# A change to a kernel

A Trainium2 kernel in raw Bass. Each change is traced through the code before it is run; then its result is given, and at the end why.

## The inputs

From the reference program:

~~~python
kernel_name = 'mk_sandwich_d1_jaxref_r4_4d6cee'
~~~

The reference program's inputs, by name, type and shape:

~~~text
L0_attn_x: float32 [8, 512, 256]
L0_attn_norm_w: float32 [256]
L0_attn_norm_b: float32 [256]
L0_attn_in_w: float32 [1024, 256]
L0_attn_in_b: float32 [1024]
L0_attn_conv_w: float32 [512, 1, 4]
L0_attn_conv_b: float32 [512]
L0_attn_xproj_w: float32 [33, 512]
L0_attn_A_log: float32 [16]
L0_attn_D: float32 [512]
L0_attn_out_w: float32 [256, 512]
L0_attn_out_b: float32 [256]
L0_ffn_n1_w: float32 [256]
L0_ffn_n2_w: float32 [256]
L0_ffn_wq: float32 [256, 256]
L0_ffn_wk: float32 [256, 256]
L0_ffn_wv: float32 [256, 256]
L0_ffn_wo: float32 [256, 256]
L0_ffn_qn_w: float32 [16]
L0_ffn_kn_w: float32 [16]
L0_ffn_gate_w: float32 [4, 256]
L0_ffn_e0_up: float32 [512, 256]
L0_ffn_e0_down: float32 [256, 512]
L0_ffn_e1_w1: float32 [512, 256]
L0_ffn_e1_w2: float32 [512, 256]
L0_ffn_e1_down: float32 [256, 512]
L0_ffn_e2_l1: float32 [512, 256]
L0_ffn_e2_l2: float32 [512, 512]
L0_ffn_e2_l3: float32 [512, 512]
L0_ffn_e2_l4: float32 [256, 512]
L0_ffn_e3_down: float32 [256, 256]
L0_ffn_e3_up: float32 [512, 256]
L0_ffn_e3_out: float32 [256, 512]
~~~

## The kernel

This version passes the check below. Parts that the changes do not touch are left out, as marked.

~~~python
from contextlib import ExitStack
import concourse.bass as bass
from concourse import mybir
F32 = mybir.dt.float32
F32R = mybir.dt.float32r
BF16 = mybir.dt.bfloat16
U32 = mybir.dt.uint32
I32 = mybir.dt.int32
ACT = mybir.ActivationFunctionType
ALU = mybir.AluOpType
AX = mybir.AxisListType
P = 128
# ... lines 13 to 15 left out
class Links:
    def __init__(self, eng, sem, per):
        self.eng, self.sem, self.per, self.base, self.k = eng, sem, per, 0, 0
# ... lines 19 to 21 left out
    def __call__(self, ins):
        self.k += 1
        ins.then_inc(self.sem, 1)
        self.eng.wait_ge(self.sem, self.base + self.k)
class Banks:
# ... lines 27 to 34 left out
    def at(self, use):
# ... lines 36 to 53 left out
    def now_full(self, ins, use):
        ins.then_inc(self.full[self.at(use)[0]], 1)
    def now_moved(self, ins, use):
        ins.then_inc(self.moved[self.at(use)[0]], 1)
# ... lines 58 to 69 left out
def alone(eng, passed):
    eng.sem_inc(passed, 1)
def one(b):
    return slice(b, b + 1) if isinstance(b, int) else bass.ds(b, 1)
def of_batch(t, b):
    return t[b] if isinstance(b, int) else t[bass.ds(b, 1)].rearrange("b p i d -> (b p) i d")
def mixer_attention_experts(nc, d, scratch, out):
    B, T, D = d["x"].shape
    NT = T // P
    KC = D // P
    DI = d["out_w"].shape[1] * P
    IC = DI // P
    HD = 16
# ... lines 83 to 86 left out
    ZM = 64
    DO = D - ZM
    SR = 96
    SLOTS = 4
    PTS = 20
    UNITS = 5
    x_dram, out_dram = (t.rearrange("b (i p) d -> b p i d", p=P) for t in (d["x"], out))
    x1_dram, xr_dram = (t.rearrange("b (i p) d -> b p i d", p=P) for t in scratch[0:2])
    q_dram, k_dram = scratch[2:4]
    with ExitStack() as ctx:
        def sem(name):
            return ctx.enter_context(nc.semaphore(name))
        def psum(name):
            return ctx.enter_context(nc.psum_tensor(name, [P, T], F32))
        banks = [psum(f"bank{i}") for i in range(8)]
        with ExitStack() as first:
            def sb(name, shape, dt=F32):
                return first.enter_context(nc.sbuf_tensor(name, shape, dt))
# ... lines 105 to 109 left out
            win_h, win_l = sb("win_h", [P, KC, 2 * DI], F32R), sb("win_l", [P, KC, 2 * DI], F32R)
            wqkv_h, wqkv_l = sb("wqkv_h", [P, KC, 3 * D], F32R), sb("wqkv_l", [P, KC, 3 * D], F32R)
            wout = sb("wout", [P, IC, D])
            wo = sb("wo", [P, KC, DO])
            wgate = sb("wgate", [P, IC, P])
            gate_col = sb("gate_col", [P, IC])
            vecs = sb("vecs", [P, d["vecs"].shape[1]])
            at = {}
# ... lines 118 to 122 left out
            b_in = sb("b_in", [P, 2 * IC])
            d2 = sb("d2", [P, IC])
            out_b = sb("out_b", [P, D])
# ... lines 126 to 129 left out
            xi = sb("xi", [P, IC, T + 3])
# ... lines 131 to 146 left out
            qS, kS = sb("qS", [P, SLOTS, 2, T], F32R), sb("kS", [P, SLOTS, 2, T], F32R)
# ... lines 148 to 151 left out
            oTs = sb("oTs", [P, T])
            rc = sb("rc", [P, NT, 4])
            otok = sb("otok", [P, NT, D])
            oT = sb("oT", [P, KC, T])
            w_stage = pt[:, 0:8, :].rearrange("p s t -> p (s t)")
            win_f = w_stage[:, 0:KC * 2 * DI].rearrange("p (k n) -> p k n", k=KC)
            wqkv_f = w_stage[:, KC * 2 * DI:KC * 2 * DI + KC * 3 * D].rearrange("p (k n) -> p k n", k=KC)
            wc = pt[:, 8:8 + IC * HD // T + 1, :].rearrange("p s t -> p (s t)")[:, 0:IC * HD].rearrange("p (c d) -> p c d", c=IC)
            MT = 1
            FRONT = {"zt": [0, 0], "in": [2, 3, 4, 5, 6, 7, 8, 9], "ht": [12, 12], "gate": [15],
                     "qk": [14, 14, 14, 16], "v": [26, 27, 28, 29], "qt": [22, 22, 24, 24], "out": [18, 20]}
            ODD = {"pv-": [2], "ot-": [4], "t-": [7, 9], "wo-": [12, 17], "pv": [14, 25, 34], "ot": [22, 28, 38],
                   "mt": [UNITS * p + MT for p in range(NPAIR)]}
            SILU, Y, STATS_OUT, X1, HZ, STATS, NORM = 13, 16, 23, 25, 32, 34, 37
            GUESS, NEWTON, SCALE = 17, (18, 18), 19
            def due(table, name, slot):
                return [i for i, s in enumerate(table[name]) if s == slot]
            def in_order(table):
                return [f"{name}{i}" for slot in range(NPAIR * UNITS) for name in table for i in due(table, name, slot)]
            f_order, o_order = in_order(FRONT), in_order(ODD)
            fb = Banks(banks[0:3], [sem(f"front_full{i}") for i in range(3)],
                       [sem(f"front_moved{i}") for i in range(3)], f_order)
            ob = Banks(banks[3:4], [sem("o_full")], [sem("o_moved")], o_order)
# ... lines 175 to 182 stand in the diff
                sem(n) for n in ("conv_done", "silu_done", "p_ready", "y_ready"))
            ub_ready, x1_ready, xin_ready, hz_ready = sem("ub_ready"), sem("x1_ready"), sem("xin_ready"), sem("hz_ready")
            h_hi, sq_summed, qk_normed, qk_hi = sem("h_hi"), sem("sq_summed"), sem("qk_normed"), sem("qk_hi")
            qk_out = [sem("qk_out0"), sem("qk_out1")]
            v_placed = sem("v_placed")
            stacked = [sem(f"stacked{i}") for i in range(SLOTS)]
            nm_ready = sem("nm_ready")
            rows = [sem("rows0"), sem("rows1")]
            o_sums, res_loaded, xr_stored = sem("o_sums"), sem("res_loaded"), sem("xr_stored")
            dve_mix, dve_qk, dve_pre = sem("dve_mix"), sem("dve_qk"), sem("dve_pre")
            pool_mix, pool_pre = sem("pool_mix"), sem("pool_pre")
            pool_x, pool_u, dve_x = sem("pool_x"), sem("pool_u"), sem("dve_x")
            passed = sem("passed")
# ... lines 196 to 207 left out
            for n, unit in enumerate(ST_UNITS):
# ... lines 209 to 225 left out
            def has_next(b):
                return not isinstance(b, int) or b < B - 1
            def is_first(b):
                return isinstance(b, int) and b == 0
# ... lines 230 to 239 stand in the diff
                            alone(sp, passed)
                            for part in range(2):
                                if c < 2:
                                    dst = q_dram[one(b), :, part, :, c, :].rearrange("b r d t -> (b r) d t")
                                else:
                                    dst = k_dram[one(b), :, :, part, c - 2, :].rearrange("b r d t -> (b r) d t")
                                sp.dma_start(dst, qkT[:, c % 2, part, :].bitcast(F32)).then_inc(qk_out[c % 2], 16)
                    def stack(b, pair):
                        s = pair % SLOTS
                        if pair == 0:
                            sp.wait_ge(qk_out[0], 64 * b + 64)
                            sp.wait_ge(qk_out[1], 64 * b + 64)
                            alone(sp, passed)
                        if pair >= SLOTS or not is_first(b):
                            sp.wait_ge(st_full, b * PU + (pair - SLOTS + 1) * UNITS)
                            alone(sp, passed)
                        q = q_dram[one(b), pair].rearrange("b l d h t -> (b l d) (h t)").unsqueeze(1)
                        k = k_dram[one(b), pair].rearrange("b d l h t -> b (d l) (h t)")
                        sp.dma_start(qS[0:4 * HD, s, :, :].bitcast(F32), q.to_broadcast([2 * HD, 2, 2 * T])).then_inc(stacked[s], 16)
                        sp.dma_start(kS[0:4 * HD, s, :, :].bitcast(F32), k.to_broadcast([2, 2 * HD, 2 * T])).then_inc(stacked[s], 16)
                    def max_rows(t, pair, slot_pair):
                        ob.wait_moved(sp, t, f"mt{slot_pair - 1}")
                        sp.dma_start(qS[SR:SR + 2, pair % SLOTS, :, :].bitcast(F32),
                                     nmT[:, pair % 2, :].bitcast(F32)).then_inc(rows[pair % 2], 16)
                    def load_residual(t, b):
                        ob.wait_full(sp, t, "t-1")
                        alone(sp, passed)
                        sp.wait_ge(xin_stored, 16 * (b + 1))
                        alone(sp, passed)
                        sp.dma_start(otok[:], of_batch(xr_dram, b)).then_inc(res_loaded, 16)
                    def store_xr(t, b):
                        ob.wait_moved(sp, t, "wo-1")
                        alone(sp, passed)
                        sp.dma_start(of_batch(xr_dram, b), otok[:]).then_inc(xr_stored, 16)
# ... lines 274 to 284 left out
                                stack(*of_pair(att, nxt, p + 4))
                            if p == 3 and tail is not None:
                                store_xr(t, tail)
                    all_turns(sp, turn)
# ... lines 289 to 300 stand in the diff
                    nc.gpsimd.affine_select(out=mask_q[:], in_=mask_q[:], compare_op=ALU.is_ge, fill=MASKED,
                                            base=0, pattern=[[-1, P]], channel_multiplier=1)
                    nc.gpsimd.affine_select(out=mask_k[:], in_=mask_k[:], compare_op=ALU.is_ge, fill=MASKED,
                                            base=0, pattern=[[1, P]], channel_multiplier=-1).then_inc(pool_pre, 1)
                    pool.wait_ge(pool_pre, 2)
                    nc.gpsimd.tensor_copy(ident16[:], ident[:]).then_inc(consts, 1)
                    link, xlink, ulink = Links(pool, pool_mix, 7), Links(pool, pool_x, 6), Links(pool, pool_u, 1)
                    tt, ts = nc.gpsimd.tensor_tensor, nc.gpsimd.tensor_scalar
                    half = minus_half
                    def two_norms(link, m_v, r0, rs, eps_out):
                        var, e, t = m_v[:, :, 1], sm[:, 6, :], sm[:, 7, :]
                        link(ts(e, var, EPS_LN, None, op0=ALU.add))
                        link(tt(r0, e, half[:, 0:NT], ALU.pow))
                        link(tt(t, var, r0, ALU.mult))
                        link(tt(e, t, r0, ALU.mult))
                        alone(pool, passed)
                        link(ts(t, e, eps_out, None, op0=ALU.add))
                        link(tt(e, t, half[:, 0:NT], ALU.pow))
                        tt(rs, e, r0, ALU.mult).then_inc(scales, 1)
                    def normed(dst, src, m_v, scale):
                        for i in range(NT):
                            last = ts(dst[:, i, :], src[:, i, :], m_v[:, i, 0:1], sm[:, scale, i:i + 1],
# ... lines 323 to 331 stand in the diff
                        alone(pool, passed)
                        two_norms(xlink, mv, sm[:, 0, :], sm[:, 1, :], EPS_LN)
                    def make_u(b):
                        if not is_first(b):
                            pool.wait_ge(x1_stored, 16 * b)
                            alone(pool, passed)
                        ulink.batch(b)
                        ulink(normed(u, x, mv, 0))
                        for i in range(NT):
                            last = tt(u[:, i, :], u[:, i, :], out_b[:], ALU.add)
                        last.then_inc(ub_ready, 1)
                    def place_v(t, b, tail):
# ... lines 344 to 347 left out
                            ob.wait_full(pool, t, "pv-0")
                        alone(pool, passed)
                        for i in range(NT):
                            last = nc.gpsimd.tensor_copy(v[:, i, :, 0:HD], v2[:, i, :].rearrange("p (h d) -> p h d", d=HD))
# ... lines 352 to 362 stand in the diff
                            b = mix
                            link.batch(b)
                            pool.wait_ge(silu_done, b + 1)
                            for c in range(IC):
                                last = tt(sz[:, c, :], sz[:, c, :], xc[:, c, :], ALU.mult)
                            last.then_inc(p_ready, 1)
                            pool.wait_ge(stats, b * 3 + 2)
                            alone(pool, passed)
                            link(ts(sm[:, 6, :], mvf[:, :, 1], EPS_LN, None, op0=ALU.add))
                            tt(sm[:, 2, :], sm[:, 6, :], half[:, 0:NT], ALU.pow).then_inc(scales, 1)
                            if has_next(b):
                                load_x(b + 1)
                            pool.wait_ge(stats, b * 3 + 3)
                            alone(pool, passed)
# ... lines 377 to 381 left out
                            pool.dma_start(of_batch(x1_dram, b), u[:]).then_inc(x1_stored, 16)
                            pool.wait_ge(xin_ready, b + 1)
                            alone(pool, passed)
                            pool.dma_start(of_batch(xr_dram, b), xin).then_inc(xin_stored, 16)
                    all_turns(pool, turn)
                    pool.wait_ge(x1_stored, 16 * B)
                    pool.wait_ge(xin_stored, 16 * B)
                @block.scalar
                def _(act):
                    activation, copy = nc.scalar.activation, ACT.Copy
# ... lines 392 to 401 stand in the diff
                    def in_proj(t, m):
                        bank = fb.wait_full(act, t, f"in{m}")
                        dst = xi[:, m, 3:] if m < IC else sz[:, m - IC, :]
                        fb.now_moved(activation(dst, bank[:], ACT.Identity, bias=b_in[:, m:m + 1]), f"in{m}")
                    def silus(t, b):
                        act.wait_ge(conv_done, b + 1)
                        for m in range(3):
                            fb.wait_moved(act, t, f"in{2 * IC - 1 - m}")
# ... lines 410 to 414 left out
                    def raw_and_squares(t, b, i):
                        bank = fb.wait_full(act, t, f"qk{i}")
                        activation(qk_raw[:, i, :], bank[:], copy)
                        act.wait_ge(sq_summed, b * NT + i + 1)
                        fb.now_moved(activation(sq[:, i % 2, :], bank[:], ACT.Square), f"qk{i}")
                    def qk_transposed(t, b, c):
                        if c >= 2 or not is_first(b):
                            act.wait_ge(qk_out[c % 2], b * 64 + (c // 2) * 32)
                        move_hi(t, f"qt{c}", qkT[:, c % 2, 0, :], at["qn_w"] if c < 2 else at["kn_w"], qk_hi)
# ... lines 424 to 437 left out
                    def o_move(t, use, dst):
                        bank = ob.wait_full(act, t, use)
                        ob.now_moved(activation(dst, bank[:], copy), use)
                    def turn(t, tail, att, nxt, qkv, mix):
                        for slot in range(PU):
# ... lines 443 to 452 left out
                                    o_move(t, f"pv{g}", oTs[:])
                            if n == MT and of_pair(att, nxt, p + 1) is not None:
                                minus_max(t, *of_pair(att, nxt, p + 1), p + 1)
                            if mix is not None:
# ... lines 457 to 463 stand in the diff
                            if mix is not None and slot == SILU:
                                silus(t, mix)
                            if mix is not None and due(FRONT, "gate", slot):
                                gate(t)
                            if qkv is not None:
                                for i in due(FRONT, "qk", slot):
                                    raw_and_squares(t, qkv, i)
                            if qkv is not None:
                                for i in due(FRONT, "v", slot):
                                    values(t, qkv, i)
                                for c in due(FRONT, "qt", slot):
                                    qk_transposed(t, qkv, c)
                    all_turns(act, turn)
                @block.vector
                def _(dve):
                    link, qlink = Links(dve, dve_mix, 2 + 7 + 1), Links(dve, dve_qk, 11)
                    xlink = Links(dve, dve_x, 1)
# ... lines 481 to 502 stand in the diff
                                      op0=ALU.subtract, op1=ALU.mult)
                        return last
                    def row_stats(link, src, m_v):
                        for i in range(NT):
                            last = nc.vector.bn_stats(st6[:, i, :], src[:, i, :])
                        link(last)
                        alone(dve, passed)
# ... lines 510 to 512 left out
                    def norm_in(b):
                        dve.wait_ge(x_loaded, 16 * (b + 1))
# ... lines 515 to 519 left out
                    def move_lo(t, use, dst, hi, w, ready, count):
                        bank = fb.wait_full(dve, t, use)
                        dve.wait_ge(ready, count)
                        fb.now_moved(stt(dst, bank[:], w, hi.bitcast(F32), ALU.mult, ALU.subtract), use)
                    def conv(t, b, step):
                        if step == 0 and not is_first(b):
# ... lines 526 to 556 left out
                    def add_x1(b, i):
                        ins = tt(u[:, 2 * i:2 * i + 2, :], x[:, 2 * i:2 * i + 2, :], z[:, 2 * i:2 * i + 2, :], ALU.add)
                        if i == 1:
                            ins.then_inc(x1_ready, 1)
                    def x1_stats(b):
                        dve.wait_ge(x1_ready, b + 1)
# ... lines 563 to 566 left out
                    def sum_squares(t, i):
                        fb.wait_moved(dve, t, f"qk{i}")
                        nc.vector.tensor_reduce(ms[:, i * 2 * H:(i + 1) * 2 * H], sq[:, i % 2, :].rearrange("p (h d) -> p h d", d=HD),
                                                AX.X, ALU.add).then_inc(sq_summed, 1)
# ... lines 571 to 594 left out
                    def minus_max(b, pair):
                        k, m = b * NPAIR + pair, mxs[:, pair % 2, :]
                        dve.wait_ge(mx_read, b * PU + (pair + 1) * UNITS + 2)
                        ts(nm[:, pair % 2, 0:8], m, -1.0, None, op0=ALU.mult).then_inc(nm_ready, 1)
                        dve.wait_ge(nm_ready, 2 * k + 1)
                        stt(nm[:, pair % 2, 8:16], m, -1.0, nm[:, pair % 2, 0:8].bitcast(F32),
                            ALU.mult, ALU.subtract).then_inc(nm_ready, 1)
                    def o_norm(t, b, g, use):
                        bank = ob.wait_full(dve, t, use)[:].rearrange("p (i q e) -> p i q e", q=4, e=32)
                        if g == 0 and not is_first(b):
                            dve.wait_ge(xr_stored, 16 * b)
                        nc.vector.reciprocal(rc[:], bank[:, :, :, HD]).then_inc(o_sums, 1)
                        dve.wait_ge(o_sums, 4 * b + g + 1)
                        for e in range(2):
                            pair = 2 * g + e
                            dst = otok[:].rearrange("p i (h f) -> p i h f", h=2)[:, :, :, HD * pair:HD * (pair + 1)]
                            last = tt(dst, bank[:, :, 2 * e:2 * e + 2, 0:HD],
                                      rc[:, :, 2 * e:2 * e + 2].unsqueeze(3).to_broadcast([P, NT, 2, HD]), ALU.mult)
                        ob.now_moved(last, use)
                    def wo_add(t, b, k):
                        bank = ob.wait_full(dve, t, f"wo-{k}")
                        dve.wait_ge(res_loaded, 16 * (b + 1))
                        dst = otok[:, 2 * k:2 * k + 2, ZM:]
                        ob.now_moved(tt(dst, bank[:, 0:2 * DO].rearrange("p (i d) -> p i d", d=DO), dst, ALU.add), f"wo-{k}")
                    def turn(t, tail, att, nxt, qkv, mix):
                        if mix is not None:
# ... lines 621 to 626 stand in the diff
                        for slot in range(PU):
                            p, n = slot // UNITS, slot % UNITS
                            if of_pair(att, nxt, p + 2) is not None:
                                maxima(*of_pair(att, nxt, p + 2), n)
                                if n == 4:
                                    minus_max(*of_pair(att, nxt, p + 2))
                            if tail is not None:
                                if due(ODD, "ot-", slot):
                                    o_norm(t, tail, 3, "ot-0")
                                for k in due(ODD, "wo-", slot):
                                    wo_add(t, tail, k)
                            if att is not None:
# ... lines 639 to 644 stand in the diff
                                    norm_in(mix + 1)
                                if slot == NORM and has_next(mix):
                                    make_z(mix + 1)
                                for c in due(FRONT, "zt", slot):
                                    move_lo(t, f"zt{c}", zT_l[:, c, :], zT_h[:, c, :], at["norm_w"][:, c:c + 1],
                                            z_hi, mix * KC + c + 1)
                            if qkv is not None:
                                for c in due(FRONT, "ht", slot):
                                    move_lo(t, f"ht{c}", zT_l[:, c, :], zT_h[:, c, :], at["n1_w"][:, c:c + 1],
                                            h_hi, qkv * KC + c + 1)
                                for i in due(FRONT, "qk", slot - 1):
# ... lines 656 to 663 left out
                                for c in due(FRONT, "qt", slot):
                                    w = at["qn_w"] if c < 2 else at["kn_w"]
                                    move_lo(t, f"qt{c}", qkT[:, c % 2, 1, :], qkT[:, c % 2, 0, :], w, qk_hi, qkv * 4 + c + 1)
                            if mix is not None:
# ... lines 668 to 670 left out
                                for k in due(FRONT, "out", slot - 1):
# ... lines 672 to 684 left out
                def _(pe):
                    mm = nc.tensor.matmul
                    def split(out_ap, stat, mov):
                        for c in range(KC):
                            (sh, sl), (mh, ml) = stat(c), mov(c)
                            for s, m in ((sh, mh), (sh, ml), (sl, mh)):
                                last = mm(out_ap, s, m, start=(c == 0 and s is sh and m is mh), stop=(c == KC - 1 and s is sl))
                        return last
                    def transposes(bank, sources):
# ... lines 694 to 707 stand in the diff
                        bank = fb.wait_free(pe, t, f"{name}{c}")
                        fb.now_full(transposes(bank, [src[:, i, c * P:(c + 1) * P] for i in range(NT)]), f"{name}{c}")
                    def in_proj(t, m):
                        if m == 0:
                            for c in range(KC):
# ... lines 713 to 715 left out
                        fb.now_full(split(bank[:], lambda c: (win_h[:, c, cols], win_l[:, c, cols]),
                                          lambda c: (zT_h[:, c, :], zT_l[:, c, :])), f"in{m}")
                    def gate(t, b):
                        pe.wait_ge(silu_done, b + 1)
                        bank = fb.wait_free(pe, t, "gate0")
                        for c in range(IC):
                            last = mm(bank[:], wgate[:, c, :], xc[:, c, :], start=(c == 0), stop=(c == IC - 1))
                        fb.now_full(last, "gate0")
                    def out_proj(t, b, k, i):
# ... lines 725 to 728 left out
                        for c in range(IC):
                            last = mm(bank[:, i * D:(i + 1) * D], sz[:, c, tok], wout[:, c, :], start=(c == 0), stop=(c == IC - 1))
# ... lines 731 to 793 left out
                    def o_proj(t, k):
# ... lines 795 to 797 left out
                        bank = ob.wait_free(pe, t, f"wo-{k}")
# ... lines 799 to 853 left out
def experts(nc, ctx, d, banks, x1_dram, xr_dram, out_dram):
    B, _, NT, D = out_dram.shape
    T = NT * P
    KC = D // P
    HC = d["e0_down"].shape[1]
    DO = d["e0_down"].shape[2]
    ZM = D - DO
    E = 4
    LARGEST = 3.4028234663852886e38
    def sb(name, shape, dt=F32):
        return ctx.enter_context(nc.sbuf_tensor(name, shape, dt))
    def sem(name):
        return ctx.enter_context(nc.semaphore(name))
    UPS = ["e2_l1", "e0_up", "e2_l2", "e3_down", "e1_w1", "e1_w2", "e2_l3", "e3_up"]
    DOWNS = ["e0_down", "e1_down", "e2_l4", "e3_out"]
    up_h = {n: sb(n + "_h", [P, *d[n].shape[1:]], F32R) for n in UPS}
    up_l = {n: sb(n + "_l", [P, *d[n].shape[1:]], F32R) for n in UPS}
    down = {n: sb(n + "_sb", [P, HC, DO]) for n in DOWNS}
    gate_w = sb("gate_w_sb", [P, KC, E])
# ... lines 873 to 888 stand in the diff
    xf = sb("xf_h", [P, KC, T], F32R), sb("xf_l", [P, KC, T], F32R)
    xr = sb("xr_sb", [P, 2, NT, D])
    x1 = sb("x1_sb", [P, 2, NT, D])
    xz = sb("xz", [P, NT, D])
# ... lines 893 to 899 left out
    up_units = [("e2_l1", m, "xf", "split") for m in range(HC)] + [("e0_up", m, "xf", 0) for m in range(HC)]
    up_units += [("e2_l2", m, "h1", "split") for m in range(HC)] + [("e3_down", m, "xf", "split") for m in range(KC)]
    for m in range(HC):
        up_units += [("e1_w1", m, "xf", "silu"), ("e1_w2", m, "xf", "times")]
    up_units += [("e2_l3", m, "h2", 2) for m in range(HC)] + [("e3_up", m, "h3", 3) for m in range(HC)]
    moving = {"xf": xf, "h1": h1, "h2": h2, "h3": h3}
    split_into = {"e2_l1": h1, "e2_l2": h2, "e3_down": h3}
    UB = Banks(banks[0:4], [sem(f"up_full{i}") for i in range(4)], [sem(f"up_moved{i}") for i in range(4)],
               2 + len(up_units))
    DB = Banks(banks[4:7], [sem(f"down_full{i}") for i in range(3)], [sem(f"down_moved{i}") for i in range(3)], 9)
    down_order = [0, 1, 3, 2]
    D_USE = {(e, k): 1 + 2 * n + k for n, e in enumerate(down_order) for k in range(2)}
    w_in = [sem(f"w_in{i}") for i in range(len(UPS))]
    w2_loaded, consts2, w_hi2, w_lo2 = sem("w2_loaded"), sem("consts2"), sem("w_hi2"), sem("w_lo2")
    x_in = [sem("x_in0"), sem("x_in1")]
    sq_in, rms_scale, xz_ready, xf_hi = sem("sq_in"), sem("rms_scale"), sem("xz_ready"), sem("xf_hi")
    exact_ready, lo_ready = sem("exact_ready"), sem("lo_ready")
    shifted, ex_ready = sem("shifted"), sem("ex_ready")
    f_stats, f_scale, out_ready = sem("f_stats"), sem("f_scale"), sem("out_ready")
    stored = [sem("stored0"), sem("stored1")]
    dve2, pool_e1, pool_ef = sem("dve2"), sem("pool_e1"), sem("pool_ef")
    passed2 = sem("passed2")
    SPLITS = 2 * HC + KC
    def each_batch(eng, turn):
        with eng.Fori(0, B // 2 - 1) as k:
            turn(2 * k, 2 * k + 1, 0)
            turn(2 * k + 1, 2 * k + 2, 1)
        turn(B - 2, B - 1, 0)
        turn(B - 1, None, 1)
# ... lines 929 to 942 stand in the diff
                    b = 2 * k + par
                    sp.wait_ge(out_ready, b + 1)
                    alone(sp, passed2)
                    sp.dma_start(of_batch(out_dram, b), x1[:, par, :, :]).then_inc(stored[par], 16)
                    sp.wait_ge(stored[par], 16 * k + 16)
                    alone(sp, passed2)
                    load(b + 2, par)
            for par in range(2):
                sp.wait_ge(out_ready, B - 2 + par + 1)
                sp.dma_start(of_batch(out_dram, B - 2 + par), x1[:, par, :, :]).then_inc(stored[par], 16)
            for par in range(2):
                sp.wait_ge(stored[par], 16 * (B // 2))
# ... lines 955 to 957 left out
        def _(pool):
# ... lines 959 to 964 left out
            tt, ts = nc.gpsimd.tensor_tensor, nc.gpsimd.tensor_scalar
            def head(b):
                pool.wait_ge(sq_in, b + 1)
                alone(pool, passed2)
                ts(e1[:], ssx[:], 1.0 / D, EPS_RMS, op0=ALU.mult, op1=ALU.add).then_inc(pool_e1, 1)
                pool.wait_ge(pool_e1, b + 1)
                tt(r2[:], e1[:], minus_half[:], ALU.pow).then_inc(rms_scale, 1)
            def turn(b, nxt, par):
# ... lines 973 to 976 left out
                ts(ef[:], mvf[:, :, 1], EPS_LN, None, op0=ALU.add).then_inc(pool_ef, 1)
                pool.wait_ge(pool_ef, b + 1)
                tt(rf[:], ef[:], minus_half[:], ALU.pow).then_inc(f_scale, 1)
# ... lines 980 to 982 left out
        def _(act):
            activation, copy = nc.scalar.activation, ACT.Copy
            for s in UB.moved + DB.moved:
                act.sem_inc(s, 1)
            def head(b, par):
                wait_loaded(act, b, par)
                for i in range(NT):
                    ins = activation(xz[:, i, :], xr[:, par, i, :], ACT.Square, accum_out=ssx[:, i:i + 1])
                ins.then_inc(sq_in, 1)
            def move_xf_hi(b):
                for c in range(KC):
                    t = UB.wait_full(act, b, c)
                    activation(xf[0][:, c, :], t[:], copy, scale=n2_w[:, c:c + 1]).then_inc(xf_hi, 1)
            def up(b, n, count):
                name, m, _, kind = up_units[n]
                t = UB.wait_full(act, b, 2 + n)
                if kind == "split":
# ... lines 1000 to 1002 left out
                    activation(exact[:, k % 2, :], t[:], ACT.Gelu).then_inc(exact_ready, 1)
                    UB.now_moved(activation(split_into[name][0][:, m, :], t[:], ACT.Gelu), 2 + n)
                elif kind == "silu":
                    if m >= 2:
                        UB.wait_moved(act, b, 2 + n - 3)
                    UB.now_moved(activation(gates[:, m % 2, :], t[:], ACT.Silu), 2 + n)
                elif kind != "times":
                    UB.now_moved(activation(hid[kind][:, m, :], t[:], ACT.Gelu), 2 + n)
            def turn(b, nxt, par):
                count = {"split": 0}
                for n in range(3 * HC + KC):
                    up(b, n, count)
                act.wait_ge(shifted, b + 1)
                activation(ex[:], dl[:], ACT.Exp).then_inc(ex_ready, 1)
                if nxt is not None:
                    head(nxt, 1 - par)
                for n in range(3 * HC + KC, len(up_units)):
# ... lines 1020 to 1032 stand in the diff
            tt, ts, stt = nc.vector.tensor_tensor, nc.vector.tensor_scalar, nc.vector.scalar_tensor_tensor
            reduce = nc.vector.tensor_reduce
            link = Links(dve, dve2, 16)
            dve.sem_inc(lo_ready, 2)
            def head(b, par):
                dve.wait_ge(rms_scale, b + 1)
                wait_loaded(dve, b, par)
                for i in range(NT):
                    last = ts(xz[:, i, :], xr[:, par, i, :], r2[:, i:i + 1], None, op0=ALU.mult)
                last.then_inc(xz_ready, 1)
            def move_xf_lo(b):
                for c in range(KC):
                    t = UB.wait_full(dve, b, c)
                    dve.wait_ge(xf_hi, b * KC + c + 1)
                    UB.now_moved(stt(xf[1][:, c, :], t[:], n2_w[:, c:c + 1], xf[0][:, c, :].bitcast(F32),
                                     ALU.mult, ALU.subtract), c)
            def wide(a):
                return a.unsqueeze(2).to_broadcast([P, NT, E])
            def logits(b):
# ... lines 1052 to 1061 left out
                tt(dl[:], lg[:], wide(m1[:]), ALU.subtract).then_inc(shifted, 1)
# ... lines 1063 to 1079 left out
            def up(b, n, count):
                name, m, _, kind = up_units[n]
                if kind == "split":
# ... lines 1083 to 1086 left out
                    tt(split_into[name][1][:, m, :], exact[:, k % 2, :], split_into[name][0][:, m, :].bitcast(F32),
                       ALU.subtract).then_inc(lo_ready, 1)
# ... lines 1089 to 1102 left out
            def last_norm(b, par):
# ... lines 1104 to 1108 left out
                alone(dve, passed2)
# ... lines 1110 to 1113 left out
                for i in range(NT):
                    last = ts(xr[:, par, i, :], xr[:, par, i, :], mvf[:, i, 0:1], rf[:, i:i + 1], op0=ALU.subtract, op1=ALU.mult)
                link(last)
                tt(x1[:, par, :, :], x1[:, par, :, :], xr[:, par, :, :], ALU.add).then_inc(out_ready, 1)
            def turn(b, nxt, par):
# ... lines 1119 to 1121 left out
                for n in range(3 * HC + KC):
                    up(b, n, count)
                choose(b)
                if nxt is not None:
                    head(nxt, 1 - par)
                for n in range(3 * HC + KC, len(up_units)):
                    up(b, n, count)
                if nxt is not None:
# ... lines 1130 to 1141 stand in the diff
            mm = nc.tensor.matmul
            def xf_transposes(b):
                pe.wait_ge(xz_ready, b + 1)
                for c in range(KC):
                    t = UB.wait_free(pe, b, c)
# ... lines 1147 to 1149 left out
            def gate(b):
                for c in range(KC):
                    UB.wait_moved(pe, b, c)
                t = DB.wait_free(pe, b, 0)
                for i in range(NT):
                    for c in range(KC):
                        for s in range(2):
                            last = mm(t[:, i * E:(i + 1) * E], xf[s][:, c, i * P:(i + 1) * P].bitcast(F32), gate_w[:, c, :],
                                      start=(c == 0 and s == 0), stop=(c == KC - 1 and s == 1))
# ... lines 1159 to 1164 stand in the diff
                    pe.wait_ge(lo_ready, b * SPLITS + 2 * HC + 2)
                if m == 0 and source == "h3":
                    pe.wait_ge(lo_ready, b * SPLITS + SPLITS + 2)
                t = UB.wait_free(pe, b, 2 + n)
                cols, chunks = slice(m * P, (m + 1) * P), d[name].shape[1]
                for c in range(chunks):
                    for j, (s, v) in enumerate(((0, 0), (0, 1), (1, 0))):
                        w = (up_h, up_l)[s][name][:, c, cols]
                        last = mm(t[:], w, moving[source][v][:, c, :], start=(c == 0 and j == 0), stop=(c == chunks - 1 and j == 2))
                UB.now_full(last, 2 + n)
            def downs(b, e):
                units = [n for n, u in enumerate(up_units) if u[3] == (e if e != 1 else "times")]
                for n in {(2 + n) % UB.n: n for n in units}.values():
                    UB.wait_moved(pe, b, 2 + n)
                w = down[DOWNS[e]]
                for k in range(2):
                    t = DB.wait_free(pe, b, D_USE[e, k])
                    for i in range(2):
                        tok = slice((2 * k + i) * P, (2 * k + i + 1) * P)
                        for c in range(HC):
                            last = mm(t[:, i * DO:(i + 1) * DO], hid[e][:, c, tok], w[:, c, :], start=(c == 0), stop=(c == HC - 1))
                    DB.now_full(last, D_USE[e, k])
            def turn(b, nxt, par):
                gate(b)
                for n in range(len(up_units)):
                    up(b, n)
                if nxt is not None:
                    xf_transposes(nxt)
                for e in down_order:
# ... lines 1194 to 1200 stand in the diff
def kernel(**inputs):
    import numpy as np
    import concourse.bacc as bacc
    from concourse.bass_utils import run_bass_kernel_spmd
    a = {n[3:]: np.asarray(v) for n, v in inputs.items()}
    def by_partition(w):
        return np.ascontiguousarray(w.reshape(w.shape[0] // P, P, -1).transpose(1, 0, 2))
    def columns(v):
        return v.reshape(-1, P).T
    zm = 64
    conv = a["attn_conv_w"][:, 0, :].reshape(-1, P, 4).transpose(1, 0, 2).reshape(P, -1)
    arrays = {
        "x": np.ascontiguousarray(a["attn_x"]),
        "in_w": by_partition(a["attn_in_w"].T),
        "wqkv": by_partition(np.concatenate([a["ffn_wq"].T, a["ffn_wk"].T, a["ffn_wv"].T], axis=1)),
        "out_w": by_partition(a["attn_out_w"].T),
        "wo": by_partition(a["ffn_wo"].T[:, zm:]),
        "xproj_w": by_partition(a["attn_xproj_w"].T),
        "vecs": np.ascontiguousarray(np.concatenate([
# ... lines 1220 to 1231 left out
    shape = arrays["x"].shape
# ... lines 1233 to 1239 left out
~~~

## The check

Each version is built for the chip and then run in the instruction-level simulator with its race detector on. The run must end, and the outputs must be finite and agree with the reference within bounds. A version can fail by a data race, a semaphore race, a deadlock, NaN or inf, wrong values, a read of memory that it has not written, or a refusal by the build. The simulator fills memory that was never written with NaN and refuses most reads of bytes that still belong to an earlier tile. The race detector takes semaphore waits and drains, with what follows from them, as order. Queue order serves between TensorE's matmuls and transposes, except in the row-tile case below; on another engine it does not order a compute instruction's write after an earlier compute instruction's read, whatever the distance. It also counts as data races, when nothing orders them, two engines on one PSUM bank and 32-partition quadrant, reads included; two matmuls from different row tiles of one tiling mode into one bank and quadrant; and two Pool instructions in which different Q7 cores both read or both write the same 16 partitions, the cores being counted from each operand's start partition. A wait on an engine's compute instruction covers its earlier compute instructions. Most reads of SBUF or PSUM bytes last written under another tensor's name are refused, padding included.

## Change 1, to the kernel above

~~~diff
--- before.py
+++ after.py
@@ -175,8 +175,8 @@
             mx_bank, st_bank = banks[4:6], banks[6:8]
             mx_full, mx_read = sem("mx_full"), sem("mx_read")
             st_full, exp_done = sem("st_full"), sem("exp_done")
-            w_loaded, consts, w_hi, bias_mm, w_ready = (
-                sem(n) for n in ("w_loaded", "consts", "w_hi", "bias_mm", "w_ready"))
+            w_loaded, rest_loaded, consts, w_hi, w_lo, bias_mm, w_ready = (
+                sem(n) for n in ("w_loaded", "rest_loaded", "consts", "w_hi", "w_lo", "bias_mm", "w_ready"))
             x_loaded, x1_stored, xin_stored = sem("x_loaded"), sem("x1_stored"), sem("xin_stored")
             stats, scales, z_ready, z_hi = sem("stats"), sem("scales"), sem("z_ready"), sem("z_hi")
             conv_done, silu_done, p_ready, y_ready = (
@@ -230,10 +230,11 @@
             with nc.Block() as block:
                 @block.sync
                 def _(sp):
-                    for dst, src in ((win_f, d["in_w"]), (wqkv_f, d["wqkv"]), (wout[:], d["out_w"]),
-                                     (wo[:], d["wo"]), (wc, d["xproj_w"][:, :, 1 + HD:1 + 2 * HD]),
-                                     (vecs[:], d["vecs"]), (out_b[:], d["out_b"])):
+                    for dst, src in ((win_f, d["in_w"]), (vecs[:], d["vecs"])):
                         sp.dma_start(dst, src).then_inc(w_loaded, 16)
+                    for dst, src in ((out_b[:], d["out_b"]), (wc, d["xproj_w"][:, :, 1 + HD:1 + 2 * HD]),
+                                     (wout[:], d["out_w"]), (wqkv_f, d["wqkv"]), (wo[:], d["wo"])):
+                        sp.dma_start(dst, src).then_inc(rest_loaded, 16)
                     def store_qk(t, b):
                         for c in range(4):
                             fb.wait_moved(sp, t, f"qt{c}")
@@ -289,12 +290,12 @@
                     sp.wait_ge(xr_stored, 16 * B)
                 @block.gpsimd
                 def _(pool):
+                    pool.dma_start(x[:], of_batch(x_dram, 0)).then_inc(x_loaded, 16)
                     nc.gpsimd.memset(ident[:], 0.0)
                     nc.gpsimd.memset(mask_q[:], 0.0)
                     nc.gpsimd.memset(mask_k[:], 0.0)
                     nc.gpsimd.memset(minus_half[:], -0.5)
-                    nc.gpsimd.memset(v[:], 1.0)
-                    nc.gpsimd.memset(xi[:], 0.0).then_inc(pool_pre, 1)
+                    nc.gpsimd.memset(xi[:, :, 0:3], 0.0).then_inc(pool_pre, 1)
                     pool.wait_ge(pool_pre, 1)
                     nc.gpsimd.affine_select(out=ident[:], in_=ident[:], compare_op=ALU.not_equal, fill=1.0,
                                             base=0, pattern=[[-1, P]], channel_multiplier=1)
@@ -323,9 +324,8 @@
                                       op0=ALU.subtract, op1=ALU.mult)
                         return last
                     def load_x(b):
-                        if not is_first(b):
-                            pool.wait_ge(x1_ready, b)
-                            alone(pool, passed)
+                        pool.wait_ge(x1_ready, b)
+                        alone(pool, passed)
                         pool.dma_start(x[:], of_batch(x_dram, b)).then_inc(x_loaded, 16)
                     def scales_of_x(b):
                         pool.wait_ge(stats, b * 3 + 1)
@@ -352,11 +352,13 @@
                         last.then_inc(v_placed, 1)
                     def turn(t, tail, att, nxt, qkv, mix):
                         if is_first(mix):
-                            load_x(mix)
                             xlink.batch(mix)
                             scales_of_x(mix)
+                            pool.wait_ge(rest_loaded, 16 * 5)
                         if mix is not None:
                             make_u(mix)
+                        if is_first(mix):
+                            nc.gpsimd.memset(v[:], 1.0)
                         if att is not None:
                             place_v(t, att, tail)
                         if mix is not None:
@@ -392,10 +394,8 @@
                     for s in fb.moved + ob.moved:
                         act.sem_inc(s, 1)
                     act.sem_inc(exp_done, 2)
-                    act.wait_ge(w_loaded, 16 * 7)
-                    activation(win_h[:], win_f, copy)
-                    activation(wqkv_h[:], wqkv_f, copy).then_inc(w_hi, 1)
-                    act.wait_ge(w_ready, 1)
+                    act.wait_ge(w_loaded, 16 * 2)
+                    activation(win_h[:], win_f, copy).then_inc(w_hi, 1)
                     def move_hi(t, use, dst, w, ready):
                         bank = fb.wait_full(act, t, use)
                         activation(dst, bank[:], copy, scale=w).then_inc(ready, 1)
@@ -457,7 +457,12 @@
                                 for c in due(FRONT, "zt", slot):
                                     move_hi(t, f"zt{c}", zT_h[:, c, :], at["norm_w"][:, c:c + 1], z_hi)
                                 for m in due(FRONT, "in", slot):
+                                    if is_first(mix) and m == 0:
+                                        act.wait_ge(w_ready, 1)
                                     in_proj(t, m)
+                                if is_first(mix) and slot == FRONT["in"][-1]:
+                                    act.wait_ge(rest_loaded, 16 * 5)
+                                    activation(wqkv_h[:], wqkv_f, copy).then_inc(w_hi, 1)
                             if qkv is not None:
                                 for c in due(FRONT, "ht", slot):
                                     move_hi(t, f"ht{c}", zT_h[:, c, :], at["n1_w"][:, c:c + 1], h_hi)
@@ -481,22 +486,28 @@
                     tt, ts, stt = nc.vector.tensor_tensor, nc.vector.tensor_scalar, nc.vector.scalar_tensor_tensor
                     dve.sem_inc(mx_read, 2)
                     dve.sem_inc(sq_summed, 2)
-                    nc.vector.memset(qS[:].bitcast(F32), 0.0)
-                    nc.vector.memset(kS[0:SR].bitcast(F32), 0.0)
-                    nc.vector.memset(kS[SR:P].bitcast(F32), 1.0)
-                    dve.wait_ge(w_loaded, 16 * 7)
-                    ts(wout[:], wout[:], 0.5, None, op0=ALU.mult)
-                    ts(d2[:], at["D"], 2.0, 1.0, op0=ALU.mult, op1=ALU.add)
-                    ts(at["qn_w"], at["qn_w"], float(HD) ** -0.5, None, op0=ALU.mult)
-                    nc.vector.tensor_reduce(gate_col[:], wc, AX.X, ALU.add).then_inc(dve_pre, 1)
-                    dve.wait_ge(dve_pre, 1)
-                    for c in range(IC):
-                        ts(wgate[:, c, :], gate_col[:, c:c + 1].to_broadcast([P, P]), 1.0 / HD, None, op0=ALU.mult)
-                    dve.wait_ge(w_hi, 1)
-                    tt(win_l[:], win_f, win_h[:].bitcast(F32), ALU.subtract)
-                    tt(wqkv_l[:], wqkv_f, wqkv_h[:].bitcast(F32), ALU.subtract)
-                    dve.wait_ge(bias_mm, 1)
-                    tt(b_in[:], mx_bank[0][:, 0:2 * IC], at["in_b"], ALU.add).then_inc(w_ready, 1)
+                    def clear_stacks():
+                        nc.vector.memset(qS[:].bitcast(F32), 0.0)
+                        nc.vector.memset(kS[0:SR].bitcast(F32), 0.0)
+                        nc.vector.memset(kS[SR:P].bitcast(F32), 1.0)
+                    def first_weights():
+                        dve.wait_ge(w_hi, 1)
+                        tt(win_l[:], win_f, win_h[:].bitcast(F32), ALU.subtract).then_inc(w_lo, 1)
+                    def biases():
+                        dve.wait_ge(bias_mm, 1)
+                        tt(b_in[:], mx_bank[0][:, 0:2 * IC], at["in_b"], ALU.add).then_inc(w_ready, 1)
+                    def other_weights():
+                        dve.wait_ge(rest_loaded, 16 * 5)
+                        ts(wout[:], wout[:], 0.5, None, op0=ALU.mult)
+                        ts(d2[:], at["D"], 2.0, 1.0, op0=ALU.mult, op1=ALU.add)
+                        ts(at["qn_w"], at["qn_w"], float(HD) ** -0.5, None, op0=ALU.mult)
+                        nc.vector.tensor_reduce(gate_col[:], wc, AX.X, ALU.add).then_inc(dve_pre, 1)
+                        dve.wait_ge(dve_pre, 1)
+                        for c in range(IC):
+                            ts(wgate[:, c, :], gate_col[:, c:c + 1].to_broadcast([P, P]), 1.0 / HD, None, op0=ALU.mult)
+                    def qkv_weights():
+                        dve.wait_ge(w_hi, 2)
+                        tt(wqkv_l[:], wqkv_f, wqkv_h[:].bitcast(F32), ALU.subtract)
                     def normed(dst, src, m_v, scale):
                         for i in range(NT):
                             last = ts(dst[:, i, :], src[:, i, :], m_v[:, i, 0:1], sm[:, scale, i:i + 1],
@@ -621,6 +632,7 @@
                             link.batch(mix)
                         if is_first(mix):
                             norm_in(mix)
+                            first_weights()
                             make_z(mix)
                         if qkv is not None:
                             qlink.batch(qkv)
@@ -639,6 +651,13 @@
                                 for g in due(ODD, "ot", slot):
                                     o_norm(t, att, g, f"ot{g}")
                             if mix is not None:
+                                if is_first(mix):
+                                    if slot == FRONT["in"][0]:
+                                        biases()
+                                        other_weights()
+                                    if slot == SILU:
+                                        qkv_weights()
+                                        clear_stacks()
                                 if slot == Y:
                                     y(t, mix)
                                 if slot == STATS and has_next(mix):
@@ -694,14 +713,14 @@
                         for i, src in enumerate(sources):
                             last = nc.tensor.transpose(bank[:, i * P:(i + 1) * P], src, ident[:])
                         return last
-                    pe.wait_ge(w_loaded, 16 * 7)
-                    pe.wait_ge(consts, 1)
+                    pe.wait_ge(w_loaded, 16 * 2)
                     for m in range(2 * IC):
                         for c in range(KC):
                             last = mm(mx_bank[0][:, m:m + 1], win_f[:, c, m * P:(m + 1) * P], at["norm_b"][:, c:c + 1],
                                       start=(c == 0), stop=(c == KC - 1))
                     last.then_inc(bias_mm, 1)
-                    pe.wait_ge(w_ready, 1)
+                    pe.wait_ge(consts, 1)
+                    pe.wait_ge(w_lo, 1)
                     def z_transposes(t, b, c, src, name, ready):
                         if c == 0:
                             pe.wait_ge(ready, b + 1)
@@ -873,16 +892,10 @@
     n2_w = sb("n2_w_sb", [P, KC])
     ident = sb("ident2", [P, P])
     minus_half = sb("minus_half2", [P, NT])
-    WORK = 4 * HC * T + 5 * T
-    work = sb("work", [P, max(WORK, sum(d[n].shape[1] * d[n].shape[2] for n in UPS))])
-    hid = [work[:, e * HC * T:(e + 1) * HC * T].rearrange("p (c t) -> p c t", t=T) for e in range(4)]
-    gates = work[:, 4 * HC * T:4 * HC * T + 2 * T].rearrange("p (s t) -> p s t", t=T)
-    exact = work[:, 4 * HC * T + 2 * T:4 * HC * T + 5 * T].rearrange("p (s t) -> p s t", t=T)
-    stage, at = {}, 0
-    for n in UPS:
-        size = d[n].shape[1] * d[n].shape[2]
-        stage[n] = work[:, at:at + size].rearrange("p (k n) -> p k n", k=d[n].shape[1])
-        at += size
+    hid = [sb(f"hidden{e}", [P, HC, T]) for e in range(4)]
+    gates, exact = sb("gates", [P, 2, T]), sb("exact", [P, 2, T])
+    stage = {"e2_l1": hid[0][:, 0:2, :], "e0_up": hid[0][:, 2:4, :], "e2_l2": hid[1][:], "e3_down": sb("stage_e3", [P, KC, D])[:],
+             "e1_w1": gates[:], "e1_w2": hid[3][:, 0:2, :], "e2_l3": hid[2][:], "e3_up": hid[3][:, 2:4, :]}
     h1 = sb("h1_h", [P, HC, T], F32R), sb("h1_l", [P, HC, T], F32R)
     h2 = sb("h2_h", [P, HC, T], F32R), sb("h2_l", [P, HC, T], F32R)
     h3 = sb("h3_h", [P, KC, T], F32R), sb("h3_l", [P, KC, T], F32R)
@@ -929,14 +942,15 @@
     with nc.Block() as block:
         @block.sync
         def _(sp):
-            for n, s in zip(UPS, w_in):
-                sp.dma_start(stage[n], d[n]).then_inc(s, 16)
-            for dst, src in [(down[n][:], d[n]) for n in DOWNS] + [(gate_w[:], d["gate_w"]), (n2_w[:], d["n2_w"])]:
-                sp.dma_start(dst, src).then_inc(w2_loaded, 16)
             def load(b, par):
                 sp.dma_start(xr[:, par, :, :], of_batch(xr_dram, b)).then_inc(x_in[par], 16)
                 sp.dma_start(x1[:, par, :, :], of_batch(x1_dram, b)).then_inc(x_in[par], 16)
-            load(0, 0)
+            for n, s in zip(UPS, w_in):
+                sp.dma_start(stage[n], d[n]).then_inc(s, 16)
+                if n == UPS[0]:
+                    load(0, 0)
+            for dst, src in [(down[n][:], d[n]) for n in DOWNS] + [(gate_w[:], d["gate_w"]), (n2_w[:], d["n2_w"])]:
+                sp.dma_start(dst, src).then_inc(w2_loaded, 16)
             load(1, 1)
             with sp.Fori(0, B // 2 - 1) as k:
                 for par in range(2):
@@ -1020,13 +1034,16 @@
                     up(b, n, count)
                 if nxt is not None:
                     move_xf_hi(nxt)
-            for n, s in zip(UPS, w_in):
-                act.wait_ge(s, 16)
-                activation(up_h[n][:], stage[n], copy).then_inc(w_hi2, 1)
+            def split_weights(names):
+                for n in names:
+                    act.wait_ge(w_in[UPS.index(n)], 16)
+                    activation(up_h[n][:], stage[n], copy).then_inc(w_hi2, 1)
+            split_weights(UPS[0:1])
+            head(0, 0)
+            split_weights(UPS[1:3])
             act.wait_ge(w2_loaded, 16 * (len(DOWNS) + 2))
-            act.wait_ge(w_lo2, len(UPS))
-            head(0, 0)
             move_xf_hi(0)
+            split_weights(UPS[3:])
             each_batch(act, turn)
         @block.vector
         def _(dve):
@@ -1130,12 +1147,17 @@
                     move_xf_lo(nxt)
                 combine(b, par)
                 last_norm(b, par)
+            def split_weights(first, last):
+                for n in range(first, last):
+                    dve.wait_ge(w_hi2, n + 1)
+                    tt(up_l[UPS[n]][:], stage[UPS[n]], up_h[UPS[n]][:].bitcast(F32), ALU.subtract).then_inc(w_lo2, 1)
             dve.wait_ge(consts2, 2)
-            for n, name in enumerate(UPS):
-                dve.wait_ge(w_hi2, n + 1)
-                tt(up_l[name][:], stage[name], up_h[name][:].bitcast(F32), ALU.subtract).then_inc(w_lo2, 1)
+            split_weights(0, 1)
             head(0, 0)
+            split_weights(1, 2)
+            dve.wait_ge(w2_loaded, 16 * (len(DOWNS) + 2))
             move_xf_lo(0)
+            split_weights(2, len(UPS))
             each_batch(dve, turn)
         @block.tensor
         def _(pe):
@@ -1159,6 +1181,8 @@
                 DB.now_full(last, 0)
             def up(b, n):
                 name, m, source, _ = up_units[n]
+                if m == 0:
+                    pe.wait_ge(w_lo2, UPS.index(name) + 1)
                 if m == 0 and source == "h1":
                     pe.wait_ge(lo_ready, b * SPLITS + HC + 2)
                 if m == 0 and source == "h2":
@@ -1194,7 +1218,6 @@
                     downs(b, e)
             pe.wait_ge(consts2, 2)
             pe.wait_ge(w2_loaded, 16 * (len(DOWNS) + 2))
-            pe.wait_ge(w_lo2, len(UPS))
             xf_transposes(0)
             each_batch(pe, turn)
 _FFN = ["e0_up", "e0_down", "e1_w1", "e1_w2", "e1_down", "e2_l1", "e2_l2", "e2_l3", "e2_l4", "e3_down", "e3_up", "e3_out"]
~~~

### Trace

1. Hunks in order.
 - Semaphores `rest_loaded` and `w_lo` are new. SP now splits the loads: `in_w` and `vecs` on `w_loaded` (32), five others on `rest_loaded` (80).
 - Pool issues the first `x` load up front, clears only `xi[:, :, 0:3]`, and clears `v` in the first turn. `load_x` loses its first-batch test.
 - ACT makes `win_h` early, and `wqkv_h` at slot 9 of the first turn. It waits `w_ready` before `in0`.
 - DVE setup is cut into five helpers: `first_weights` before `make_z`, `biases` and `other_weights` at slot 2, `qkv_weights` and `clear_stacks` at slot 13.
 - PE waits `w_loaded` 32, `consts`, `w_lo`.
 - Experts: `work` becomes `hid`, `gates`, `exact`, `stage_e3`; the stages alias them. `load(0, 0)` is earlier, weight splits interleave with `head` and `move_xf`, and PE waits `w_lo2` per weight.

2. Load counts. `w_loaded` gets 2 x 16 = 32, and both waiters ask 32. `rest_loaded` gets 5 x 16 = 80, and Pool, ACT and DVE all ask 80. The Trainium skill's DMA page says only the full count means that all data landed; every wait is for the full total, so no partial count is read.

3. Does start-up deadlock? PE waits `w_loaded`, emits `bias_mm`, then waits `w_lo`. DVE does `norm_in(0)` (needs `x_loaded`, issued first by Pool), then `first_weights` (needs `w_hi` 1, from ACT after `w_loaded` only), then `make_z` (needs `scales`, from Pool after `stats`). Pool's `rest_loaded` wait comes after `scales_of_x`. No cycle. Slot 0: zt passes from PE to ACT to DVE. Slot 2: ACT waits `w_ready`, which DVE raises in `biases` from the already issued `bias_mm`. Slot 13: DVE waits `w_hi` 2, which ACT raises at slot 9 after `in7`; the in-banks are moved by ACT alone. The start-up runs through.

4. Bias data. `mx_bank[0]` is written by PE and read by DVE after `bias_mm`. Could later PE writes into that bank meet the read? PE passes banks moved by ACT, whose `in0` move follows `w_ready`; attention comes at least a turn later. `norm_b`, `norm_w` and `in_b` lie in `vecs`, in the first group; DVE reaches them behind ACT's or PE's wait. Ordered.

5. `wgate` and `wout`. DVE writes them at slot 2. PE's `gate` waits `silu_done`; ACT's silus wait `conv_done`, raised by DVE after conv, which needs the in-projections from slot 2 onward. The wait covers earlier DVE instructions, `wgate` included. `out_proj` comes at 18 and 20 behind later DVE work. `d2` and `qn_w` precede `gate_col`'s `dve_pre` increment, and DVE waits it, so its own later reads are ordered too. `gate_col` itself is read after that wait.

6. `wqkv_f` and `wc` are views of `pt`, now read until slot 13 of turn one. Does anything write `pt` sooner? The exponentials belong to attention. The `qkv` stage follows `hz` of slot 32, so it is in a later turn, and attention later still. Left-out lines could hold another view of `pt`; besides `w_stage` and `win_f` no printed one does. `wqkv_l` reaches PE through the later ht moves: `move_lo` increments on DVE after `qkv_weights`. `wqkv_h` is earlier on ACT than `move_hi`, whose `h_hi` DVE waits for. Closed by that chain.

7. Stacks. `clear_stacks` clears `qS`, `kS` at slot 13 of turn one. SP's first write into them is `stack` for pair 0, which waits `qk_out` 64; those DMAs follow `fb.wait_moved` on qt uses, which DVE moves in the next turn. So the clears precede the fills, and later pairs sit behind the same SP waits.

8. `v`. The memset has no increment. In the same Pool turn `link(ts(...))` increments `pool_mix` and Pool waits on it, covering the memset before any `place_v`. PE gets `v` through `v_placed`. With `xi[:, :, 0:3]`, ACT writes `xi[:, m, 3:]`, disjoint; the other bytes are all written by in-projection. DVE's conv reads the head after `scales`, later on Pool than `pool_pre`. `out_b` is covered by the Pool wait before `make_u`.

9. `load_x` is now called only with b + 1: first call `load_x(1)` waits `x1_ready` 1, correct, with no use at b = 0.

10. Expert shapes. HC = 4, T = 512 fit the stage slices: `e2_l1` [P,2,512] in half of `hid[0]`, `e2_l2` [P,4,512] in `hid[1]`. Old `work`: 21 x 512 = 10752 floats. New: 8192 + 1024 + 1024 + 512 = 10752. No growth. `exact` falls from three slots to two; printed use is `k % 2`.

11. Stage reuse: can a hidden write land on an unsplit weight? Units run in UPS order, and PE waits `w_lo2 >= index + 1`.
 - `hid[0]` is written by `e0_up` (wait 2): stages 0, 1 are consumed.
 - `gates` by `e1_w1` (wait 5): stage 4 is consumed.
 - `hid[1]` by `e1_w2` (wait 6): stage 2 is consumed.
 - `hid[2]` by `e2_l3` (wait 7): stage 6 is consumed.
 - `hid[3]` by `e3_up` (wait 8): stages 5 and 7 are consumed.
 Each writer waits on PE's full signal. ACT's own reads precede the `w_hi2` that DVE waited for. No overlap survives.

12. Expert start order. ACT: split 0, head, splits 1 and 2, `w2_loaded` 96, `move_xf_hi`, splits 3 to 7. DVE: split 0 (`w_hi2` 1), head (`rms_scale` from Pool via ACT's `sq_in`), split 1, `w2_loaded`, `move_xf_lo`, splits 2 to 7. PE's transposes need `xz_ready` from the DVE head. ACT's move needs only PE; DVE's needs `xf_hi`. No wait looks forward in a circle. `n2_w` is covered on both engines by `w2_loaded`. Inside the loop, after the first batch, the constant `w_lo2` waits are already met.

13. `load(0, 0)` moved within the same SP queue; it increments `x_in[0]` by 32 as before, and `load(1, 1)` uses the other semaphore. Its destinations `xr` and `x1` alias no stage.

14. Weighing. No fault stands. The riskiest access is the longer-lived staging: `wqkv_f` in `pt` and the expert stages under `hid`. The latter is closed by `pe.wait_ge(w_lo2, UPS.index(name) + 1)`, the former by attention following at least a turn later. Remaining doubt lies in left-out views. The forecast is a pass.

Verdict before the run: it passes the check (chance of passing: 86 in 100).

### Result

The version passed the check.

## Why change 1 passed

A near version deadlocked:

~~~text
DeadlockException: Deadlock detected!
simulate(): machine quiescent with 11 timeline(s) still parked — deadlock:
  Core 0: PE waits for DVE, DVE waits for PE.
  The program has branches, so an instruction said to be still to come may never run.
  Core 0: PE is stuck at I-3960 (EventSemaphore, just before kernel.py:714): w_ready (Sem118) is 0 and must be >= 1. DVE I-2132 (TensorTensor, kernel.py:498) would add 1, but comes 4 instructions after I-2126, where DVE is stuck.
[cut]
~~~

From that version to this one:

~~~diff
--- before.py
+++ after.py
@@ -722,5 +722,4 @@
                     pe.wait_ge(consts, 1)
                     pe.wait_ge(w_lo, 1)
-                    pe.wait_ge(w_ready, 1)
                     def z_transposes(t, b, c, src, name, ready):
                         if c == 0:
~~~

The likeliest place to break was the start-up ring around the bias. `b_in` is now formed by DVE in `biases()`, called at slot `FRONT["in"][0]`, which is 2. In slot 0 DVE already runs `move_lo` for `zt0` and `zt1`, each starting with `fb.wait_full`, so DVE needs PE's z transposes before it can raise `w_ready`. PE must therefore not wait for `w_ready` before those transposes.

The passing version keeps this. In its set-up PE waits only for `w_loaded`, `consts` and `w_lo`, and `first_weights()` raises `w_lo` before `make_z`. The wait for `w_ready` stands on ACT, the engine that reads `b_in`: `act.wait_ge(w_ready, 1)` just before `in_proj` with m = 0. By then `zt` has been passed.

The near version differs by one line, `pe.wait_ge(w_ready, 1)` after the `w_lo` wait. Its message says that PE is stuck with `w_ready` 0, and that DVE I-2132, which would add 1, comes 4 instructions after I-2126, where DVE is stuck. The printed part does not name DVE's wait; it is likely the `zt` `fb.wait_full`.

The deciding rule comes from the code and the message: an engine must not wait for an increment that follows, on the other engine, a wait for its own later work.

The trace in hindsight. The forecast was right. Step 3 decided it: it puts the `zt` moves at slot 0, before `biases` at slot 2, and finds that `bias_mm` is already issued. That is the order which the near version broke.

The recounts agree: 32 and 80 for the loads, 96 for `w2_loaded`, 10752 floats before and after, and the `w_lo2` thresholds 2, 5, 6, 7 and 8.

Steps 4 and 5 lean on left-out lines for the layout of `vecs` and for `conv` and `out_proj`. Step 6 leans on them for other views of `pt`, and step 11 for the writer of `hid[1]`. The pass settles these doubts for the simulator's check; no chip run is shown.

To carry over. When set-up work moves into an engine's first turn, list the waits that now precede its increment there. Then check that no engine waits for that increment before it does the work those waits need.
